# A change to a kernel

A Trainium2 kernel in raw Bass. Each change is traced through the code before it is run; then its result is given, and at the end why.

## The inputs

From the reference program:

~~~python
kernel_name = 'mk_conv_preact_d2_conv_nchw16_35c695'
~~~

The reference program's inputs, by name, type and shape:

~~~text
x: float32 [8, 16, 512, 512]
L0_conv_w_fft_real: float32 [16, 16, 3, 3, 3]
L0_conv_w_fft_imag: float32 [16, 16, 3, 3, 3]
L0_conv_rot_w: float32 [3, 16]
L0_conv_rot_b: float32 [3]
L0_conv_bn_gamma: float32 [3]
L0_conv_bn_beta: float32 [3]
L1_conv_weight: float32 [16, 16, 3, 3]
~~~

## The kernel

This version passes the check below. Parts that the changes do not touch are left out, as marked.

~~~python
from contextlib import ExitStack
import concourse.bass as bass
from concourse import mybir
F32 = mybir.dt.float32
F16 = mybir.dt.float16
ALU = mybir.AluOpType
ACT = mybir.ActivationFunctionType
AX = mybir.AxisListType
B, C, H, W = 8, 16, 512, 512
P = 128
NPIX = H * W
GROUP = 2
K3 = 27
PITCH = W // 2 + 1
TROWS = H // 4 + 1
FOUT = TROWS * PITCH
FIN = (TROWS + 1) * PITCH + 1
BANK = 512
CB = 3
CH = CB * BANK
NFULL = FOUT // CH
NCH = NFULL + 1
TAIL = FOUT - NFULL * CH
TWIN = FIN - NFULL * CH
ROWS_CH = 6
NS = 4
RING = NS * CH
STEPS = 2 * NCH
LAG = 3
BNLAG = 4
LEAD = 8
GN_EPS, BN_EPS = 1e-5, 1e-5
YS = 16.0
WS = 64.0
PXP = NPIX // P
ACHUNK = 4096
NACH = PXP * C // ACHUNK
ASLOTS = 4
_COLS = [("mask_g", 128), ("fold", 16), ("gm", 128), ("rep", 128), ("pair", 16), ("id16", 16),
         ("ones", 128), ("id0", 256), ("id1", 256), ("pmask", 2), ("row0", 1), ("rown", 1),
         ("u", 9), ("v", 9), ("cm", 4), ("sm", 3)]
COL = {}
# ... lines 43 to 46 left out
NCONST = _at
def conv_program(nc, x_pix, x_tiles, wf, rotw, small, w1band, consts, out):
    ctx = ExitStack()
    with ctx:
        def sb(name, shape, dt=F32):
            return ctx.enter_context(nc.sbuf_tensor(name, shape, dt))
        def sem(name):
            return ctx.enter_context(nc.semaphore(name))
        img = sb("img", [P, LEAD + FIN + 1])
        xy = sb("xy", [P, NS, CH])
        nat = sb("nat", [P, 2, RING + 2], F16)
        shf = sb("shf", [P, 2, 2, CH + 2], F16)
        wc = sb("wc", [P, 2, 2, 2, 2, 64], F16)
        cst = sb("cst", [P, NCONST])
        w32 = sb("w32", [P, 256])
        w132 = sb("w132", [P, 256])
        wtmp = sb("wtmp", [P, 256])
        stats = sb("stats", [P, (CB * NFULL + 2) * 6])
        gnp = sb("gnp", [P, 3, B])
        cur = sb("cur", [P, 2, 3])
# ... lines 67 to 73 left out
        zerof = sb("zerof", [P, PITCH])
        ps = ctx.enter_context(nc.psum_tensor("ps", [P, 8, 512], F32))
        taps = nc.dram_tensor("taps_scratch", [B, C, 5, 5, C], F32).ap()
        bands = nc.dram_tensor("bands_scratch", [B, P, 256], F32).ap()
        apix = img[:, 0:ASLOTS * ACHUNK].rearrange("p (s n) -> p s n", s=ASLOTS)
        o = ASLOTS * ACHUNK
# ... lines 80 to 92 left out
        def c(name, parts=P):
            a, z = COL[name]
            return cst[0:parts, a:z]
# ... lines 96 to 106 left out
        dve_step = sem("dve_step")
        x_in = [sem(f"x_in{s}") for s in range(NS)]
        w_in = sem("w_in")
        y_ready = sem("y_ready")
        hi_ready = sem("hi_ready")
        lo_ready = sem("lo_ready")
        shf_in = [sem(f"shf_in{s}") for s in range(2)]
        w_ready = sem("w_ready")
        pe_done = sem("pe_done")
        evac_done = sem("evac_done")
# ... lines 117 to 120 left out
        out_done = [sem(f"out_done{s}") for s in range(2)]
        y_raw = sem("y_raw")
        lo_part = sem("lo_part")
        row_done = sem("row_done")
        col_done = sem("col_done")
        passed = sem("passed")
        def hold(eng, signal, value):
            eng.wait_ge(signal, value)
            eng.sem_inc(passed, 1)
        block = ctx.enter_context(nc.Block())
        def step(b, layer, n):
            return b * STEPS + layer * NCH + n
        def ring(layer, r):
            return (layer * NCH + r) % NS
        def shf_count(b, layer, i, r):
            s = ring(layer, r)
            rounds = b * (STEPS // NS) + (layer * NCH) // NS + i + ((layer * NCH) % NS + r) // NS
            return rounds * (64 if s % 2 == 0 else 80) + (32, 32, 64, 80)[s]
        HALF = NCH // 2
        @block.sync
        def _(sp):
            for dst, src in ((cst[:, :], consts), (rw[:, :], rotw), (smallp[:, :], small),
                             (wfs[:, :], wf), (w132[:, :], w1band)):
                sp.dma_start(dst, src).then_inc(const_in, 16)
            with sp.Fori(0, B) as b:
                with sp.Fori(0, NACH // ASLOTS) as jj:
# ... lines 147 to 152 left out
            hold(sp, zve, Z_ZPAD)
# ... lines 154 to 161 left out
            for half in range(2):
                for r in range(2):
                    for ci in range(2):
                        g = ((half * 2 + r) * 2 + ci) * C
                        for kind in range(2):
                            row = 2 * (half if kind == 0 else 1 - half) + r
                            for dj in range(2):
                                cc = 2 * dj + ci
                                for a in range(2):
                                    m = ((kind * 2 + dj) * 2 + a) * 32
                                    src = taps[:, :, row + a, cc:cc + 2, :].rearrange("b c q o -> c b (q o)")
                                    sp.dma_start(band0[g:g + C, :, m:m + 32], src).then_inc(zdma, 16)
                                    n += 1
            hold(sp, zdma, 16 * n)
            sp.dma_start(bands.rearrange("b p m -> p b m"), band0).then_inc(zdma, 16)
            hold(sp, zdma, 16 * (n + 1))
            def load_x(b, i, r, width=CH):
                n = i * NS + r
                hold(sp, lo_ready, step(b, 0, n) + 1)
                sp.dma_start(xy[:, r, 0:width], x_tiles[b, :, bass.ds(n * CH, width)]).then_inc(x_in[r], 16)
            def make_shifted(t, layer, r, last=False):
                hold(sp, lo_ready, t + (5 if last else 6))
                hold(sp, pe_done, t + 3)
                s = ring(layer, r)
                q, base, width = s % 2, s * CH, (TAIL if last else CH) + 1
                sp.dma_start(shf[64:128, q, :, 0:width], nat[64:128, :, base:base + width]).then_inc(shf_in[q], 16)
                cuts = [0, width] if s < NS - 1 else [0, min(CH - PITCH, width // 2 if last else CH), width]
                for a, z in zip(cuts[:-1], cuts[1:]):
                    src = (base + PITCH + a) % RING
                    sp.dma_start(shf[0:64, q, :, a:z], nat[0:64, :, src:src + z - a]).then_inc(shf_in[q], 16)
            def store(b, i, r, width=CH):
                n = i * 2 + r
                hold(sp, evac_done, step(b, 1, n) + 9)
                hold(sp, out_done[r], 16 * (b * HALF + i + HALF))
                sp.dma_start(out[b, :, bass.ds(n * CH, width)], img[:, bass.ds(LEAD + n * CH, width)]
                             ).then_inc(out_done[r], 16)
            def store_late(b, k):
                n = NCH - 4 + k
                store(b, n // 2, n % 2, TAIL if n == NFULL else CH)
            with sp.Fori(0, B) as b:
                t0 = step(b, 0, 0)
                for n in range(NS):
                    load_x(b, 0, n)
                hold(sp, w_ready, 2 * b + 1)
                sp.dma_start(w32[:, :], bands[b]).then_inc(w_in, 16)
                for n in range(NS):
                    load_x(b, 1, n)
                    with sp.If(b > 0):
                        store_late(nc.s_assert_within(b - 1, 0, B - 1, skip_runtime_bounds_check_because="b > 0 here"), n)
                    make_shifted(t0 + n, 0, n)
                with sp.Fori(1, 4) as i:
                    for r in range(NS):
                        load_x(b, i + 1, r)
                        make_shifted(t0 + i * NS + r, 0, r)
                load_x(b, 5, 0)
                make_shifted(t0 + 16, 0, 0)
                load_x(b, 5, 1, TWIN)
                for n in range(17, NCH):
                    make_shifted(t0 + n, 0, n % NS, last=(n == NFULL))
                t1 = step(b, 1, 0)
                for n in range(NS):
                    make_shifted(t1 + n, 1, n)
                with sp.Fori(1, 5) as i:
                    for r in range(NS):
                        make_shifted(t1 + i * NS + r, 1, r)
                        store(b, i * 2 + r // 2 - 2, r % 2)
                make_shifted(t1 + 20, 1, 0)
                store(b, 8, 0)
                make_shifted(t1 + 21, 1, 1, last=True)
                store(b, 8, 1)
            for k in range(4):
                store_late(B - 1, k)
            for r in range(2):
                sp.wait_ge(out_done[r], 16 * (B + 1) * HALF)
        @block.tensor
        def _(pe):
            pe.sem_inc(a_gram, ASLOTS)
            pe.sem_inc(pe_done, 4)
            pe.wait_ge(a_zero, 1)
            with pe.Fori(0, B // 2) as bb:
                for h in range(2):
                    b = bb * 2 + h
                    acc = ps[:, h, 0:P]
                    pe.wait_ge(a_mask, b + 1)
                    nc.tensor.matmul(acc, zerof[:, 0:P], zerof[:, 0:P], start=True, stop=False)
                    with pe.Fori(0, NACH // ASLOTS) as jj:
                        for s in range(ASLOTS):
                            pe.wait_ge(a_in[s], 16 * (b * (NACH // ASLOTS) + jj + 1))
                            for q in range(ACHUNK // P):
                                blk = apix[:, s, q * P:(q + 1) * P]
                                mm = nc.tensor.matmul(acc, blk, blk, start=False, stop=False)
                            mm.then_inc(a_gram, 1)
                    nc.tensor.matmul(acc, zerof[:, 0:P], zerof[:, 0:P], start=False, stop=True).then_inc(zpe, 1)
            done = B
            def mm(out_, lhs, rhs, last=True):
                m = nc.tensor.matmul(out_, lhs, rhs, start=True, stop=True)
                if last:
                    m.then_inc(zpe, 1)
            pe.wait_ge(const_in, 16 * 5)
            pe.wait_ge(zve, Z_SUMS)
            for h in range(2):
                mm(ps[0:C, 2 + h, 0:512], c("fold"), gmask[:, 4 * h:4 * h + 4, :].rearrange("p b q -> p (b q)"), False)
            for b in range(B):
                mm(ps[0:C, 4, b:b + 1], sumc[:, b, :], c("ones")[:, 0:1], b == B - 1)
            pe.wait_ge(zve, Z_MOM)
            mm(ps[0:C, 4, 16:32], c("pair", C), zc[0:C, 0:16])
            pe.wait_ge(zve, Z_WA)
            for b in range(B):
                mm(ps[0:C, 4, 64 + 3 * b:67 + 3 * b], gram[:, b, :], zc[0:C, 72 + 3 * b:75 + 3 * b], b == B - 1)
            pe.wait_ge(zve, Z_FORMS)
            mm(ps[:, 5, 0:72], c("ones", C), zc[0:C, 96:168], False)
            mm(ps[:, 5, 128:152], c("rep", C), zc[0:C, 40:64])
            pe.wait_ge(zve, Z_T)
            mm(ps[0:9 * B, 6, 0:256], zt[:, :], wfs[:, :])
            def chunk(b, layer, i, r, width=CH, last=False):
                n = i * NS + r
                t = step(b, layer, n)
                s = ring(layer, r)
                pe.wait_ge(lo_ready, t + (5 if last else 6))
                pe.wait_ge(evac_done, t + 7)
                pe.wait_ge(shf_in[s % 2], shf_count(b, layer, i, r))
                for q in range((width + BANK - 1) // BANK):
                    w = min(BANK, width - q * BANK)
                    k = 0
                    for whl, xhl in ((0, 0), (1, 0), (0, 1)):
                        for dj in range(2):
                            for kind in range(2):
                                at_ = q * BANK + dj
                                tiles = shf[:, s % 2, xhl, at_:at_ + w] if kind else \
                                    nat[:, xhl, s * CH + at_:s * CH + at_ + w]
                                done = nc.tensor.matmul(
                                    ps[64 * kind:64 * kind + 64, CB * (s % 2) + q, 0:w],
                                    wc[:, layer, whl, kind, dj, :], tiles, start=(k == 0), stop=(k == 5))
                            k += 1
                done.then_inc(pe_done, 1)
            with pe.Fori(0, B) as b:
                for layer in range(2):
                    if layer == 1:
                        pe.wait_ge(st_in, b + 1)
                        nc.tensor.matmul(ps[:, 6, 0:2], c("gm"), sm[:, 2:4], start=True, stop=True).then_inc(st_pe, 1)
                    hold(pe, w_ready, 2 * b + layer + 2)
                    with pe.Fori(0, 5) as i:
                        for r in range(NS):
                            chunk(b, layer, i, r)
                    chunk(b, layer, 5, 0)
                    chunk(b, layer, 5, 1, TAIL, last=True)
        @block.scalar
        def _(act):
            act.sem_inc(evac_done, 8)
            act.wait_ge(zve, Z_VAR)
            nc.scalar.activation(zc[0:C, 64:72], zc[0:C, 32:40], ACT.Sqrt).then_inc(zac, 1)
            act.wait_ge(zve, Z_BNVAR)
            nc.scalar.activation(zc[:, 176:179], zc[:, 172:175], ACT.Sqrt).then_inc(zac, 1)
            act.wait_ge(zve, Z_ANGLE)
            nc.scalar.activation(zc[:, 232:240], zc[:, 224:232], ACT.Tanh).then_inc(zac, 1)
            act.wait_ge(zve, Z_COSARG)
            nc.scalar.activation(zc[:, 248:256], zc[:, 240:248], ACT.Sin).then_inc(zac, 1)
            act.wait_ge(zve, Z_PHASE)
            nc.scalar.activation(zc[:, 272:288], zc[:, 256:272], ACT.Sin).then_inc(zac, 1)
            def round_hi(b, layer, i, r, width=CH):
                t = step(b, layer, i * NS + r)
                s = ring(layer, r)
                act.wait_ge(y_ready, t + 1)
                act.wait_ge(pe_done, t + 1)
                nc.scalar.activation(nat[:, 0, s * CH:s * CH + width], xy[:, s, 0:width], ACT.Identity
                                     ).then_inc(hi_ready, 1)
            def evacuate(b, layer, i, r, width=CH):
                n = i * 2 + r
                t = step(b, layer, n)
                if layer == 0:
                    act.wait_ge(out_done[r], 16 * (b * HALF + i + 1))
                act.wait_ge(pe_done, t + 5)
                banks = ps[:, CB * r:CB * r + CB, :].rearrange("p a b -> p (a b)")
                nc.scalar.activation(img[:, bass.ds(LEAD + n * CH, width)], banks[:, 0:width], ACT.Identity,
                                     bias=cur[:, layer, 0:1], scale=1.0 / (YS * WS)).then_inc(evac_done, 1)
            def evacuate_n(b, layer, n):
                evacuate(b, layer, n // 2, n % 2, TAIL if n == NFULL else CH)
            with act.Fori(0, B) as b:
                for layer in range(2):
                    for n in range(NS):
                        round_hi(b, layer, 0, n)
                        if n >= LAG:
                            evacuate_n(b, layer, n - LAG)
                        elif layer == 0:
                            with act.If(b > 0):
                                evacuate_n(nc.s_assert_within(b - 1, 0, B - 1, skip_runtime_bounds_check_because="b > 0 here"),
                                           1, NCH - LAG + n)
                    with act.Fori(1, 5) as i:
                        for r in range(NS):
                            round_hi(b, layer, i, r)
                            evacuate(b, layer, i * 2 + (r + 1) // 2 - 2, (r + 1) % 2)
                    for n in (20, 21):
                        round_hi(b, layer, 5, n % NS, TWIN if n == NFULL else CH)
                        evacuate_n(b, layer, n - LAG)
                    if layer == 0:
                        for n in range(NCH - LAG, NCH):
                            evacuate_n(b, 0, n)
                        act.wait_ge(st_var, b + 1)
                        nc.scalar.activation(sm[:, 8:9], sm[:, 7:8], ACT.Sqrt).then_inc(st_std, 1)
            for n in range(NCH - LAG, NCH):
                evacuate_n(B - 1, 1, n)
        @block.vector
        def _(ve):
            V = nc.vector
            ve.sem_inc(a_sum, ASLOTS)
            ve.sem_inc(a_mask, 2)
            ve.sem_inc(lo_ready, 4)
            ve.sem_inc(w_ready, 1)
            ve.sem_inc(out_done[0], 16 * HALF)
            ve.sem_inc(out_done[1], 16 * HALF)
            V.memset(zero[:, :], 0.0)
            V.memset(zerof[:, :], 0.0).then_inc(a_zero, 1)
            V.memset(img[:, LEAD + FOUT:], 0.0).then_inc(dve_step, 1)
            ve.wait_ge(const_in, 16 * 5)
            with ve.Fori(0, B // 2) as bb:
                for h in range(2):
                    b = bb * 2 + h
                    with ve.Fori(0, NACH // ASLOTS) as jj:
                        for s in range(ASLOTS):
                            ve.wait_ge(a_in[s], 16 * (b * (NACH // ASLOTS) + jj + 1))
                            V.tensor_reduce(psums[:, b, bass.ds(jj * ASLOTS + s, 1), :].rearrange("p j c -> p (j c)"),
                                            apix[:, s, :].rearrange("p (k c) -> p c k", c=C),
# ... lines 384 to 387 left out
            count = [0]
            def link(ins):
                count[0] += 1
                ins.then_inc(zve, 1)
                ve.wait_ge(zve, count[0])
                return count[0]
            pe_steps = [B]
            act_steps = [0]
            def after_pe():
                pe_steps[0] += 1
                ve.wait_ge(zpe, pe_steps[0])
            def after_act():
                act_steps[0] += 1
                ve.wait_ge(zac, act_steps[0])
            def at(k, n):
                assert k == n, (k, n)
# ... lines 404 to 425 left out
            def newton(inv, std, var, tmp):
                link(V.reciprocal(inv, std))
                link(V.tensor_tensor(tmp, inv, inv, ALU.mult))
                link(V.tensor_tensor(tmp, tmp, var, ALU.mult))
                link(V.tensor_scalar(tmp, tmp, -0.5, 1.5, ALU.mult, ALU.add))
                link(V.tensor_tensor(inv, inv, tmp, ALU.mult))
# ... lines 432 to 452 left out
            def bo(a):
                return a.rearrange("p (b o) -> p b o", o=3)
            def ob(a):
                return a.rearrange("p (b o) -> p o b", o=3)
# ... lines 457 to 513 left out
            at(link(V.tensor_copy(tapsb, ps[0:9 * B, 6, 0:256])), Z_TAPS)
            V.tensor_scalar(w132[:, :], w132[:, :], WS, None, ALU.mult).then_inc(dve_step, 1)
            ve.wait_ge(dve_step, 2)
            PER_IMAGE = 1 + 2 + 2 + 4 + 2 + 7 + 2
            mark = [0]
            def chain(ins, b):
                mark[0] += 1
                ins.then_inc(dve_step, 1)
                ve.wait_ge(dve_step, b * PER_IMAGE + mark[0] + 2)
            def weights(b, layer, w):
                chain(V.scalar_tensor_tensor(wtmp[:, :], c("id0" if layer == 0 else "id1"), cur[:, layer, 2:3], w,
                                             ALU.mult, ALU.add), b)
                hi = wc[:, layer, 0].rearrange("p a b m -> p (a b m)")
                lo = wc[:, layer, 1].rearrange("p a b m -> p (a b m)")
                chain(V.tensor_copy(hi, wtmp[:, :]), b)
                V.tensor_tensor(lo, wtmp[:, :], hi, ALU.subtract).then_inc(w_ready, 1)
            def normalize(dst, src, layer):
                return V.tensor_scalar(dst, src, cur[:, layer, 0:1], cur[:, layer, 1:2], ALU.subtract, ALU.mult)
            def split_lo(b, layer, i, r, width=CH):
                t = step(b, layer, i * NS + r)
                s = ring(layer, r)
                ve.wait_ge(hi_ready, t + 1)
                lo = V.tensor_tensor(nat[:, 1, s * CH:s * CH + width], xy[:, s, 0:width],
                                     nat[:, 0, s * CH:s * CH + width], ALU.subtract)
                if s == 0:
                    lo.then_inc(lo_part, 1)
                    ve.wait_ge(lo_part, b * 11 + layer * 6 + i + 1)
                    V.tensor_copy(nat[:, :, RING:RING + 1], nat[:, :, 0:1]).then_inc(lo_ready, 1)
                else:
                    lo.then_inc(lo_ready, 1)
            def y0(b, i, r, first=False, last=False):
                n = i * NS + r
                width, rows = (TWIN, 5) if last else (CH, ROWS_CH)
                ve.wait_ge(x_in[r], 16 * (b * (6 if r < 2 else 5) + i + 1))
                normalize(xy[:, r, 0:width], xy[:, r, 0:width], 0).then_inc(y_raw, 1)
                ve.wait_ge(y_raw, b * NCH + n + 1)
                if first:
                    V.tensor_copy(xy[:, r, 1:PITCH], zerof[:, 1:PITCH])
                if last:
                    V.tensor_copy(xy[:, r, TAIL + 1:TAIL + PITCH], zerof[:, 1:PITCH])
                edge = xy[:, r, bass.ds(n * (ROWS_CH * PITCH - CH), (rows - 1) * PITCH + 1)]
                V.tensor_copy(edge[:, 0:(rows - 1) * PITCH + 1:PITCH], zero[:, 0:rows]).then_inc(y_ready, 1)
            def mask_row(b, first):
                at_ = LEAD + (0 if first else FOUT - PITCH)
                V.tensor_scalar(img[:, at_:at_ + PITCH], img[:, at_:at_ + PITCH],
                                c("row0" if first else "rown"), None, ALU.mult).then_inc(row_done, 1)
                hold(ve, row_done, 2 * b + (1 if first else 2))
            def sum_x1(b, n, last=False):
                width, rows = (TAIL, 4) if last else (CH, ROWS_CH)
                ve.wait_ge(evac_done, step(b, 0, n) + 9)
                if last:
                    mask_row(b, False)
                pairs = img[:, bass.ds(LEAD - 1 + n * (ROWS_CH * PITCH), rows * PITCH)].rearrange(
                    "p (k s) -> p k s", s=PITCH)[:, :, 0:2]
                V.tensor_tensor(pairs, pairs, c("pmask").unsqueeze(1).to_broadcast([P, rows, 2]),
                                ALU.mult).then_inc(col_done, 1)
                ve.wait_ge(col_done, b * NCH + n + 1)
                for k in range((width + BANK - 1) // BANK):
                    w = min(BANK, width - BANK * k)
                    ins = V.bn_stats(stats[:, bass.ds((n * CB + k) * 6, 6)],
                                     img[:, bass.ds(LEAD + n * CH + BANK * k, w)])
                return ins
            def y1(b, i, r, width=CH):
                n = i * NS + r
                s = ring(1, r)
                ve.wait_ge(lo_ready, step(b, 1, n) + 1)
                normalize(xy[:, s, 0:width], img[:, bass.ds(LEAD + n * CH, width)], 1).then_inc(y_ready, 1)
            with ve.Fori(0, B) as b:
                mark[0] = 0
                chain(V.tensor_copy(cur[:, 0, :], gnp[:, :, bass.ds(b, 1)].rearrange("p f b -> p (f b)")), b)
                y0(b, 0, 0, first=True)
                y0(b, 0, 1)
                split_lo(b, 0, 0, 0)
                ve.wait_ge(w_in, 16 * (b + 1))
                weights(b, 0, w32[:, :])
                split_lo(b, 0, 0, 1)
                for n in (2, 3):
                    y0(b, 0, n)
                    split_lo(b, 0, 0, n)
                ve.wait_ge(evac_done, step(b, 0, 0) + 9)
                mask_row(b, True)
                with ve.Fori(1, 5) as i:
                    for r in range(NS):
                        y0(b, i, r)
                        sum_x1(b, (i - 1) * NS + r)
                        split_lo(b, 0, i, r)
                y0(b, 5, 0)
                sum_x1(b, 16)
                split_lo(b, 0, 5, 0)
                y0(b, 5, 1, last=True)
                sum_x1(b, 17)
                split_lo(b, 0, 5, 1, TWIN)
                for n in range(18, NFULL):
                    sum_x1(b, n)
                mark[0] += 1
                sum_x1(b, NFULL, last=True).then_inc(dve_step, 1)
# ... lines 610 to 635 left out
                weights(b, 1, w132[:, :])
                per_image = mark[0]
                for n in range(1, 3):
                    y1(b, 0, n + 1)
                    split_lo(b, 1, 0, n)
                y1(b, 1, 0)
                split_lo(b, 1, 0, 3)
                with ve.Fori(1, 5) as i:
                    for r in range(NS):
                        y1(b, i + (r + 1) // NS, (r + 1) % NS)
                        split_lo(b, 1, i, r)
                y1(b, 5, 1, TWIN)
                split_lo(b, 1, 5, 0)
                split_lo(b, 1, 5, 1, TWIN)
            assert per_image == PER_IMAGE, (per_image, PER_IMAGE)
Z_ZPAD = 1
Z_SUMS = 2
Z_MOM = Z_SUMS + 4 + 16
Z_VAR = Z_MOM + 4
Z_WA = Z_VAR + 5 + 3 + 3
Z_FORMS = Z_WA + 1 + 6 + 1
Z_BNVAR = Z_FORMS + 2 + 2 + 3 + 2 + 3 + 2 + 2
Z_ANGLE = Z_BNVAR + 5 + 1 + 3 + 1
Z_COSARG = Z_ANGLE + 1
Z_PHASE = Z_COSARG + 2
Z_T = Z_PHASE + 10 + 6 + 18
Z_TAPS = Z_T + 1
def constants():
    import numpy as np
    k = np.zeros((P, NCONST), np.float32)
    def put(name, a):
        lo, hi = COL[name]
        a = np.asarray(a, np.float32)
        k[0:a.shape[0], lo:hi] = a.reshape(a.shape[0], hi - lo)
# ... lines 670 to 681 left out
    for kind in range(2):
# ... lines 683 to 702 left out
    put("cm", np.tile(np.abs(fs)[:, None] == np.arange(4), (2, 1)))
    put("sm", np.tile((np.abs(fs)[:, None] == np.arange(1, 4)) * np.sign(fs)[:, None], (2, 1)))
# ... lines 705 to 710 left out
    rows = np.zeros((B, 4, 2, C, TROWS + 1, PITCH), np.float32)
# ... lines 712 to 732 left out
def kernel(x, L0_conv_w_fft_real, L0_conv_w_fft_imag, L0_conv_rot_w, L0_conv_rot_b, L0_conv_bn_gamma,
# ... lines 734 to 740 left out
    args = [nc.dram_tensor(name, a.shape, F32, kind="ExternalInput").ap() for name, a in arrays.items()]
    out = nc.dram_tensor("out", (B, P, FOUT), F32, kind="ExternalOutput").ap()
# ... lines 743 to 747 left out
~~~

## The check

Each version is built for the chip and then run in the instruction-level simulator with its race detector on. The run must end, and the outputs must be finite and agree with the reference within bounds. A version can fail by a data race, a semaphore race, a deadlock, NaN or inf, wrong values, a read of memory that it has not written, or a refusal by the build. The simulator fills memory that was never written with NaN and refuses most reads of bytes that still belong to an earlier tile. The race detector takes semaphore waits and drains, with what follows from them, as order. Queue order serves between TensorE's matmuls and transposes, except in the row-tile case below; on another engine it does not order a compute instruction's write after an earlier compute instruction's read, whatever the distance. It also counts as data races, when nothing orders them, two engines on one PSUM bank and 32-partition quadrant, reads included; two matmuls from different row tiles of one tiling mode into one bank and quadrant; and two Pool instructions in which different Q7 cores both read or both write the same 16 partitions, the cores being counted from each operand's start partition. A wait on an engine's compute instruction covers its earlier compute instructions. Most reads of SBUF or PSUM bytes last written under another tensor's name are refused, padding included.

## Change 1, to the kernel above

~~~diff
--- before.py
+++ after.py
@@ -16,18 +16,22 @@
 FOUT = TROWS * PITCH
 FIN = (TROWS + 1) * PITCH + 1
 BANK = 512
-CB = 3
+CB = 2
 CH = CB * BANK
 NFULL = FOUT // CH
 NCH = NFULL + 1
 TAIL = FOUT - NFULL * CH
 TWIN = FIN - NFULL * CH
-ROWS_CH = 6
-NS = 4
+ROWS_CH = 4
+NS = 6
 RING = NS * CH
+NP = 3
 STEPS = 2 * NCH
-LAG = 3
-BNLAG = 4
+THIRD = NCH // NP
+AHEAD = 5
+LAG = 5
+SUM_LAG = 7
+PRIMED = 8
 LEAD = 8
 GN_EPS, BN_EPS = 1e-5, 1e-5
 YS = 16.0
@@ -53,9 +57,8 @@
         def sem(name):
             return ctx.enter_context(nc.semaphore(name))
         img = sb("img", [P, LEAD + FIN + 1])
-        xy = sb("xy", [P, NS, CH])
         nat = sb("nat", [P, 2, RING + 2], F16)
-        shf = sb("shf", [P, 2, 2, CH + 2], F16)
+        shf = sb("shf", [P, NS, 2, CH + 2], F16)
         wc = sb("wc", [P, 2, 2, 2, 2, 64], F16)
         cst = sb("cst", [P, NCONST])
         w32 = sb("w32", [P, 256])
@@ -75,8 +78,9 @@
         ps = ctx.enter_context(nc.psum_tensor("ps", [P, 8, 512], F32))
         taps = nc.dram_tensor("taps_scratch", [B, C, 5, 5, C], F32).ap()
         bands = nc.dram_tensor("bands_scratch", [B, P, 256], F32).ap()
-        apix = img[:, 0:ASLOTS * ACHUNK].rearrange("p (s n) -> p s n", s=ASLOTS)
-        o = ASLOTS * ACHUNK
+        o = LEAD + AHEAD * CH
+        apix = img[:, o:o + ASLOTS * ACHUNK].rearrange("p (s n) -> p s n", s=ASLOTS)
+        o += ASLOTS * ACHUNK
         psums = img[:, o:o + B * NACH * C].rearrange("p (b j c) -> p b j c", b=B, j=NACH)
         o += B * NACH * C
         gmask = img[:, o:o + B * P].rearrange("p (b q) -> p b q", b=B)
@@ -110,7 +114,7 @@
         y_ready = sem("y_ready")
         hi_ready = sem("hi_ready")
         lo_ready = sem("lo_ready")
-        shf_in = [sem(f"shf_in{s}") for s in range(2)]
+        shf_in = [sem(f"shf_in{s}") for s in range(NS)]
         w_ready = sem("w_ready")
         pe_done = sem("pe_done")
         evac_done = sem("evac_done")
@@ -118,7 +122,7 @@
         st_pe = sem("st_pe")
         st_var = sem("st_var")
         st_std = sem("st_std")
-        out_done = [sem(f"out_done{s}") for s in range(2)]
+        out_done = [sem(f"out_done{s}") for s in range(NP)]
         y_raw = sem("y_raw")
         lo_part = sem("lo_part")
         row_done = sem("row_done")
@@ -128,15 +132,16 @@
             eng.wait_ge(signal, value)
             eng.sem_inc(passed, 1)
         block = ctx.enter_context(nc.Block())
-        def step(b, layer, n):
-            return b * STEPS + layer * NCH + n
+        def step(b, layer, i, r):
+            return b * STEPS + layer * NCH + i * NS + r
         def ring(layer, r):
             return (layer * NCH + r) % NS
-        def shf_count(b, layer, i, r):
-            s = ring(layer, r)
-            rounds = b * (STEPS // NS) + (layer * NCH) // NS + i + ((layer * NCH) % NS + r) // NS
-            return rounds * (64 if s % 2 == 0 else 80) + (32, 32, 64, 80)[s]
-        HALF = NCH // 2
+        def rounds(b, layer, i, r):
+            return b * (STEPS // NS) + i + (layer * NCH + r) // NS
+        def width_of(n):
+            return TAIL if n == NFULL else CH
+        def first_of(b):
+            return nc.s_assert_within(b - 1, 0, B - 1, skip_runtime_bounds_check_because="b > 0 here")
         @block.sync
         def _(sp):
             for dst, src in ((cst[:, :], consts), (rw[:, :], rotw), (smallp[:, :], small),
@@ -150,6 +155,9 @@
                         hold(sp, a_sum, k + 1)
                         sp.dma_start(apix[:, s, :], x_pix[b, :, bass.ds((jj * ASLOTS + s) * ACHUNK, ACHUNK)]
                                      ).then_inc(a_in[s], 16)
+            for n in range(AHEAD):
+                sp.dma_start(img[:, LEAD + n * CH:LEAD + (n + 1) * CH], x_tiles[0, :, n * CH:(n + 1) * CH]
+                             ).then_inc(x_in[n], 16)
             hold(sp, zve, Z_ZPAD)
             sp.dma_start(taps.rearrange("b c p q o -> (b c) (p q o)"), zpad).then_inc(zdma, 16)
             hold(sp, zdma, 16)
@@ -176,67 +184,70 @@
             sp.dma_start(bands.rearrange("b p m -> p b m"), band0).then_inc(zdma, 16)
             hold(sp, zdma, 16 * (n + 1))
             def load_x(b, i, r, width=CH):
+                hold(sp, out_done[r % NP], 16 * (b * THIRD + i * 2 + r // NP + 1))
                 n = i * NS + r
-                hold(sp, lo_ready, step(b, 0, n) + 1)
-                sp.dma_start(xy[:, r, 0:width], x_tiles[b, :, bass.ds(n * CH, width)]).then_inc(x_in[r], 16)
-            def make_shifted(t, layer, r, last=False):
-                hold(sp, lo_ready, t + (5 if last else 6))
-                hold(sp, pe_done, t + 3)
+                sp.dma_start(img[:, bass.ds(LEAD + n * CH, width)], x_tiles[b, :, bass.ds(n * CH, width)]
+                             ).then_inc(x_in[r % NS], 16)
+            def make_shifted(b, layer, i, r, last=False):
+                hold(sp, lo_ready, step(b, layer, i, r) + (1 if last else 2))
                 s = ring(layer, r)
-                q, base, width = s % 2, s * CH, (TAIL if last else CH) + 1
-                sp.dma_start(shf[64:128, q, :, 0:width], nat[64:128, :, base:base + width]).then_inc(shf_in[q], 16)
+                base, width = s * CH, (TAIL if last else CH) + 1
+                sp.dma_start(shf[64:128, s, :, 0:width], nat[64:128, :, base:base + width]).then_inc(shf_in[s], 16)
                 cuts = [0, width] if s < NS - 1 else [0, min(CH - PITCH, width // 2 if last else CH), width]
                 for a, z in zip(cuts[:-1], cuts[1:]):
                     src = (base + PITCH + a) % RING
-                    sp.dma_start(shf[0:64, q, :, a:z], nat[0:64, :, src:src + z - a]).then_inc(shf_in[q], 16)
+                    sp.dma_start(shf[0:64, s, :, a:z], nat[0:64, :, src:src + z - a]).then_inc(shf_in[s], 16)
             def store(b, i, r, width=CH):
-                n = i * 2 + r
-                hold(sp, evac_done, step(b, 1, n) + 9)
-                hold(sp, out_done[r], 16 * (b * HALF + i + HALF))
+                hold(sp, evac_done, step(b, 1, i, r) + 1 + PRIMED)
+                hold(sp, out_done[r % NP], 16 * (b * THIRD + i * 2 + r // NP + THIRD))
+                n = i * NS + r
                 sp.dma_start(out[b, :, bass.ds(n * CH, width)], img[:, bass.ds(LEAD + n * CH, width)]
-                             ).then_inc(out_done[r], 16)
+                             ).then_inc(out_done[r % NP], 16)
             def store_late(b, k):
-                n = NCH - 4 + k
-                store(b, n // 2, n % 2, TAIL if n == NFULL else CH)
+                n = NCH - LAG + k
+                store(b, 0, n, width_of(n))
             with sp.Fori(0, B) as b:
-                t0 = step(b, 0, 0)
-                for n in range(NS):
-                    load_x(b, 0, n)
                 hold(sp, w_ready, 2 * b + 1)
                 sp.dma_start(w32[:, :], bands[b]).then_inc(w_in, 16)
+                with sp.If(b > 0):
+                    for n in range(AHEAD):
+                        load_x(first_of(b) + 1, 0, n)
                 for n in range(NS):
-                    load_x(b, 1, n)
                     with sp.If(b > 0):
-                        store_late(nc.s_assert_within(b - 1, 0, B - 1, skip_runtime_bounds_check_because="b > 0 here"), n)
-                    make_shifted(t0 + n, 0, n)
+                        if n < LAG:
+                            store_late(first_of(b), n)
+                    load_x(b, 0, n + AHEAD)
+                    make_shifted(b, 0, 0, n)
                 with sp.Fori(1, 4) as i:
                     for r in range(NS):
-                        load_x(b, i + 1, r)
-                        make_shifted(t0 + i * NS + r, 0, r)
-                load_x(b, 5, 0)
-                make_shifted(t0 + 16, 0, 0)
-                load_x(b, 5, 1, TWIN)
-                for n in range(17, NCH):
-                    make_shifted(t0 + n, 0, n % NS, last=(n == NFULL))
-                t1 = step(b, 1, 0)
+                        load_x(b, i, r + AHEAD)
+                        make_shifted(b, 0, i, r)
+                for n in range(24, NCH):
+                    if n + AHEAD < NCH:
+                        load_x(b, 0, n + AHEAD, CH if n + AHEAD < NFULL else TWIN)
+                    make_shifted(b, 0, 0, n, last=(n == NFULL))
                 for n in range(NS):
-                    make_shifted(t1 + n, 1, n)
+                    make_shifted(b, 1, 0, n)
+                    if n >= LAG:
+                        store(b, 0, n - LAG)
                 with sp.Fori(1, 5) as i:
                     for r in range(NS):
-                        make_shifted(t1 + i * NS + r, 1, r)
-                        store(b, i * 2 + r // 2 - 2, r % 2)
-                make_shifted(t1 + 20, 1, 0)
-                store(b, 8, 0)
-                make_shifted(t1 + 21, 1, 1, last=True)
-                store(b, 8, 1)
-            for k in range(4):
+                        make_shifted(b, 1, i, r)
+                        if r >= LAG:
+                            store(b, i, r - LAG)
+                        else:
+                            store(b, i - 1, r + NS - LAG)
+                for n in range(30, NCH):
+                    make_shifted(b, 1, 0, n, last=(n == NFULL))
+                    store(b, 0, n - LAG)
+            for k in range(LAG):
                 store_late(B - 1, k)
-            for r in range(2):
-                sp.wait_ge(out_done[r], 16 * (B + 1) * HALF)
+            for r in range(NP):
+                sp.wait_ge(out_done[r], 16 * (B + 1) * THIRD)
         @block.tensor
         def _(pe):
             pe.sem_inc(a_gram, ASLOTS)
-            pe.sem_inc(pe_done, 4)
+            pe.sem_inc(pe_done, NS)
             pe.wait_ge(a_zero, 1)
             with pe.Fori(0, B // 2) as bb:
                 for h in range(2):
@@ -274,12 +285,11 @@
             pe.wait_ge(zve, Z_T)
             mm(ps[0:9 * B, 6, 0:256], zt[:, :], wfs[:, :])
             def chunk(b, layer, i, r, width=CH, last=False):
-                n = i * NS + r
-                t = step(b, layer, n)
+                t = step(b, layer, i, r)
                 s = ring(layer, r)
-                pe.wait_ge(lo_ready, t + (5 if last else 6))
-                pe.wait_ge(evac_done, t + 7)
-                pe.wait_ge(shf_in[s % 2], shf_count(b, layer, i, r))
+                pe.wait_ge(lo_ready, t + (1 if last else 2))
+                pe.wait_ge(evac_done, t + 1 - NP + PRIMED)
+                pe.wait_ge(shf_in[s], (48 if s == NS - 1 else 32) * (rounds(b, layer, i, r) + 1))
                 for q in range((width + BANK - 1) // BANK):
                     w = min(BANK, width - q * BANK)
                     k = 0
@@ -287,10 +297,10 @@
                         for dj in range(2):
                             for kind in range(2):
                                 at_ = q * BANK + dj
-                                tiles = shf[:, s % 2, xhl, at_:at_ + w] if kind else \
+                                tiles = shf[:, s, xhl, at_:at_ + w] if kind else \
                                     nat[:, xhl, s * CH + at_:s * CH + at_ + w]
                                 done = nc.tensor.matmul(
-                                    ps[64 * kind:64 * kind + 64, CB * (s % 2) + q, 0:w],
+                                    ps[64 * kind:64 * kind + 64, CB * (s % NP) + q, 0:w],
                                     wc[:, layer, whl, kind, dj, :], tiles, start=(k == 0), stop=(k == 5))
                             k += 1
                 done.then_inc(pe_done, 1)
@@ -303,11 +313,11 @@
                     with pe.Fori(0, 5) as i:
                         for r in range(NS):
                             chunk(b, layer, i, r)
-                    chunk(b, layer, 5, 0)
-                    chunk(b, layer, 5, 1, TAIL, last=True)
+                    for n in range(30, NCH):
+                        chunk(b, layer, 0, n, width_of(n), last=(n == NFULL))
         @block.scalar
         def _(act):
-            act.sem_inc(evac_done, 8)
+            act.sem_inc(evac_done, PRIMED)
             act.wait_ge(zve, Z_VAR)
             nc.scalar.activation(zc[0:C, 64:72], zc[0:C, 32:40], ACT.Sqrt).then_inc(zac, 1)
             act.wait_ge(zve, Z_BNVAR)
@@ -319,59 +329,57 @@
             act.wait_ge(zve, Z_PHASE)
             nc.scalar.activation(zc[:, 272:288], zc[:, 256:272], ACT.Sin).then_inc(zac, 1)
             def round_hi(b, layer, i, r, width=CH):
-                t = step(b, layer, i * NS + r)
+                t = step(b, layer, i, r)
                 s = ring(layer, r)
                 act.wait_ge(y_ready, t + 1)
-                act.wait_ge(pe_done, t + 1)
-                nc.scalar.activation(nat[:, 0, s * CH:s * CH + width], xy[:, s, 0:width], ACT.Identity
+                hold(act, pe_done, t + 1)
+                nc.scalar.activation(nat[:, 0, s * CH:s * CH + width],
+                                     img[:, bass.ds(LEAD + (i * NS + r) * CH, width)], ACT.Identity
                                      ).then_inc(hi_ready, 1)
             def evacuate(b, layer, i, r, width=CH):
-                n = i * 2 + r
-                t = step(b, layer, n)
-                if layer == 0:
-                    act.wait_ge(out_done[r], 16 * (b * HALF + i + 1))
-                act.wait_ge(pe_done, t + 5)
-                banks = ps[:, CB * r:CB * r + CB, :].rearrange("p a b -> p (a b)")
-                nc.scalar.activation(img[:, bass.ds(LEAD + n * CH, width)], banks[:, 0:width], ACT.Identity,
-                                     bias=cur[:, layer, 0:1], scale=1.0 / (YS * WS)).then_inc(evac_done, 1)
-            def evacuate_n(b, layer, n):
-                evacuate(b, layer, n // 2, n % 2, TAIL if n == NFULL else CH)
+                hold(act, pe_done, step(b, layer, i, r) + 1 + NS)
+                at_ = CB * (ring(layer, r) % NP)
+                banks = ps[:, at_:at_ + CB, :].rearrange("p a b -> p (a b)")
+                nc.scalar.activation(img[:, bass.ds(LEAD + (i * NS + r) * CH, width)], banks[:, 0:width],
+                                     ACT.Identity, bias=cur[:, layer, 0:1], scale=1.0 / (YS * WS)
+                                     ).then_inc(evac_done, 1)
             with act.Fori(0, B) as b:
                 for layer in range(2):
                     for n in range(NS):
                         round_hi(b, layer, 0, n)
                         if n >= LAG:
-                            evacuate_n(b, layer, n - LAG)
+                            evacuate(b, layer, 0, n - LAG)
                         elif layer == 0:
                             with act.If(b > 0):
-                                evacuate_n(nc.s_assert_within(b - 1, 0, B - 1, skip_runtime_bounds_check_because="b > 0 here"),
-                                           1, NCH - LAG + n)
+                                evacuate(first_of(b), 1, 0, NCH - LAG + n, width_of(NCH - LAG + n))
                     with act.Fori(1, 5) as i:
                         for r in range(NS):
                             round_hi(b, layer, i, r)
-                            evacuate(b, layer, i * 2 + (r + 1) // 2 - 2, (r + 1) % 2)
-                    for n in (20, 21):
-                        round_hi(b, layer, 5, n % NS, TWIN if n == NFULL else CH)
-                        evacuate_n(b, layer, n - LAG)
+                            if r >= LAG:
+                                evacuate(b, layer, i, r - LAG)
+                            else:
+                                evacuate(b, layer, i - 1, r + NS - LAG)
+                    for n in range(30, NCH):
+                        round_hi(b, layer, 0, n, TWIN if n == NFULL else CH)
+                        evacuate(b, layer, 0, n - LAG)
                     if layer == 0:
                         for n in range(NCH - LAG, NCH):
-                            evacuate_n(b, 0, n)
+                            evacuate(b, 0, 0, n, width_of(n))
                         act.wait_ge(st_var, b + 1)
                         nc.scalar.activation(sm[:, 8:9], sm[:, 7:8], ACT.Sqrt).then_inc(st_std, 1)
             for n in range(NCH - LAG, NCH):
-                evacuate_n(B - 1, 1, n)
+                evacuate(B - 1, 1, 0, n, width_of(n))
         @block.vector
         def _(ve):
             V = nc.vector
             ve.sem_inc(a_sum, ASLOTS)
             ve.sem_inc(a_mask, 2)
-            ve.sem_inc(lo_ready, 4)
             ve.sem_inc(w_ready, 1)
-            ve.sem_inc(out_done[0], 16 * HALF)
-            ve.sem_inc(out_done[1], 16 * HALF)
+            for r in range(NP):
+                ve.sem_inc(out_done[r], 16 * THIRD)
             V.memset(zero[:, :], 0.0)
             V.memset(zerof[:, :], 0.0).then_inc(a_zero, 1)
-            V.memset(img[:, LEAD + FOUT:], 0.0).then_inc(dve_step, 1)
+            V.memset(img[:, 0:LEAD], 0.0).then_inc(dve_step, 1)
             ve.wait_ge(const_in, 16 * 5)
             with ve.Fori(0, B // 2) as bb:
                 for h in range(2):
@@ -513,7 +521,6 @@
             after_pe()
             at(link(V.tensor_copy(tapsb, ps[0:9 * B, 6, 0:256])), Z_TAPS)
             V.tensor_scalar(w132[:, :], w132[:, :], WS, None, ALU.mult).then_inc(dve_step, 1)
-            ve.wait_ge(dve_step, 2)
             PER_IMAGE = 1 + 2 + 2 + 4 + 2 + 7 + 2
             mark = [0]
             def chain(ins, b):
@@ -530,43 +537,47 @@
             def normalize(dst, src, layer):
                 return V.tensor_scalar(dst, src, cur[:, layer, 0:1], cur[:, layer, 1:2], ALU.subtract, ALU.mult)
             def split_lo(b, layer, i, r, width=CH):
-                t = step(b, layer, i * NS + r)
                 s = ring(layer, r)
-                ve.wait_ge(hi_ready, t + 1)
-                lo = V.tensor_tensor(nat[:, 1, s * CH:s * CH + width], xy[:, s, 0:width],
+                ve.wait_ge(hi_ready, step(b, layer, i, r) + 1)
+                lo = V.tensor_tensor(nat[:, 1, s * CH:s * CH + width],
+                                     img[:, bass.ds(LEAD + (i * NS + r) * CH, width)],
                                      nat[:, 0, s * CH:s * CH + width], ALU.subtract)
                 if s == 0:
                     lo.then_inc(lo_part, 1)
-                    ve.wait_ge(lo_part, b * 11 + layer * 6 + i + 1)
+                    ve.wait_ge(lo_part, rounds(b, layer, i, r) + 1)
                     V.tensor_copy(nat[:, :, RING:RING + 1], nat[:, :, 0:1]).then_inc(lo_ready, 1)
                 else:
                     lo.then_inc(lo_ready, 1)
-            def y0(b, i, r, first=False, last=False):
+            def y0(b, i, r, width=CH):
+                ve.wait_ge(x_in[r % NS], 16 * (b * (6 if r % NS < 3 else 5) + i + r // NS + 1))
+                chunk = img[:, bass.ds(LEAD + (i * NS + r) * CH, width)]
+                normalize(chunk, chunk, 0).then_inc(y_raw, 1)
+            def zero_edge(b, i, r, last=False):
                 n = i * NS + r
-                width, rows = (TWIN, 5) if last else (CH, ROWS_CH)
-                ve.wait_ge(x_in[r], 16 * (b * (6 if r < 2 else 5) + i + 1))
-                normalize(xy[:, r, 0:width], xy[:, r, 0:width], 0).then_inc(y_raw, 1)
+                rows = 3 if last else ROWS_CH
                 ve.wait_ge(y_raw, b * NCH + n + 1)
-                if first:
-                    V.tensor_copy(xy[:, r, 1:PITCH], zerof[:, 1:PITCH])
+                if type(n) is int and n == 0:
+                    V.tensor_copy(img[:, LEAD + 1:LEAD + PITCH], zerof[:, 1:PITCH])
                 if last:
-                    V.tensor_copy(xy[:, r, TAIL + 1:TAIL + PITCH], zerof[:, 1:PITCH])
-                edge = xy[:, r, bass.ds(n * (ROWS_CH * PITCH - CH), (rows - 1) * PITCH + 1)]
+                    V.tensor_copy(img[:, LEAD + FOUT + 1:LEAD + FOUT + PITCH], zerof[:, 1:PITCH])
+                edge = img[:, bass.ds(LEAD + n * (ROWS_CH * PITCH), (rows - 1) * PITCH + 1)]
                 V.tensor_copy(edge[:, 0:(rows - 1) * PITCH + 1:PITCH], zero[:, 0:rows]).then_inc(y_ready, 1)
             def mask_row(b, first):
                 at_ = LEAD + (0 if first else FOUT - PITCH)
                 V.tensor_scalar(img[:, at_:at_ + PITCH], img[:, at_:at_ + PITCH],
                                 c("row0" if first else "rown"), None, ALU.mult).then_inc(row_done, 1)
                 hold(ve, row_done, 2 * b + (1 if first else 2))
-            def sum_x1(b, n, last=False):
-                width, rows = (TAIL, 4) if last else (CH, ROWS_CH)
-                ve.wait_ge(evac_done, step(b, 0, n) + 9)
+            def mask_columns(b, i, r, last=False):
+                ve.wait_ge(evac_done, step(b, 0, i, r) + 1 + PRIMED)
                 if last:
                     mask_row(b, False)
-                pairs = img[:, bass.ds(LEAD - 1 + n * (ROWS_CH * PITCH), rows * PITCH)].rearrange(
+                rows = 2 if last else ROWS_CH
+                pairs = img[:, bass.ds(LEAD - 1 + (i * NS + r) * (ROWS_CH * PITCH), rows * PITCH)].rearrange(
                     "p (k s) -> p k s", s=PITCH)[:, :, 0:2]
                 V.tensor_tensor(pairs, pairs, c("pmask").unsqueeze(1).to_broadcast([P, rows, 2]),
                                 ALU.mult).then_inc(col_done, 1)
+            def sum_x1(b, i, r, width=CH):
+                n = i * NS + r
                 ve.wait_ge(col_done, b * NCH + n + 1)
                 for k in range((width + BANK - 1) // BANK):
                     w = min(BANK, width - BANK * k)
@@ -574,39 +585,38 @@
                                      img[:, bass.ds(LEAD + n * CH + BANK * k, w)])
                 return ins
             def y1(b, i, r, width=CH):
-                n = i * NS + r
-                s = ring(1, r)
-                ve.wait_ge(lo_ready, step(b, 1, n) + 1)
-                normalize(xy[:, s, 0:width], img[:, bass.ds(LEAD + n * CH, width)], 1).then_inc(y_ready, 1)
+                chunk = img[:, bass.ds(LEAD + (i * NS + r) * CH, width)]
+                normalize(chunk, chunk, 1).then_inc(y_ready, 1)
+            def step0(b, i, r, last=False):
+                mask_columns(b, i, r - SUM_LAG)
+                y0(b, i, r, TWIN if last else CH)
+                sum_x1(b, i, r - SUM_LAG)
+                zero_edge(b, i, r, last)
+                split_lo(b, 0, i, r - 1)
             with ve.Fori(0, B) as b:
                 mark[0] = 0
                 chain(V.tensor_copy(cur[:, 0, :], gnp[:, :, bass.ds(b, 1)].rearrange("p f b -> p (f b)")), b)
-                y0(b, 0, 0, first=True)
-                y0(b, 0, 1)
-                split_lo(b, 0, 0, 0)
-                ve.wait_ge(w_in, 16 * (b + 1))
-                weights(b, 0, w32[:, :])
-                split_lo(b, 0, 0, 1)
-                for n in (2, 3):
+                for n in range(SUM_LAG):
                     y0(b, 0, n)
-                    split_lo(b, 0, 0, n)
-                ve.wait_ge(evac_done, step(b, 0, 0) + 9)
+                    if n > 0:
+                        split_lo(b, 0, 0, n - 1)
+                    zero_edge(b, 0, n)
+                    if n == 1:
+                        ve.wait_ge(w_in, 16 * (b + 1))
+                        weights(b, 0, w32[:, :])
+                ve.wait_ge(evac_done, step(b, 0, 0, 0) + 1 + PRIMED)
                 mask_row(b, True)
-                with ve.Fori(1, 5) as i:
-                    for r in range(NS):
-                        y0(b, i, r)
-                        sum_x1(b, (i - 1) * NS + r)
-                        split_lo(b, 0, i, r)
-                y0(b, 5, 0)
-                sum_x1(b, 16)
-                split_lo(b, 0, 5, 0)
-                y0(b, 5, 1, last=True)
-                sum_x1(b, 17)
-                split_lo(b, 0, 5, 1, TWIN)
-                for n in range(18, NFULL):
-                    sum_x1(b, n)
+                with ve.Fori(0, 4) as i:
+                    for r in range(SUM_LAG, SUM_LAG + NS):
+                        step0(b, i, r)
+                step0(b, 0, 31)
+                step0(b, 0, 32, last=True)
+                split_lo(b, 0, 0, NFULL, TWIN)
+                for n in range(NCH - SUM_LAG, NCH):
+                    mask_columns(b, 0, n, last=(n == NFULL))
+                    ins = sum_x1(b, 0, n, width_of(n))
                 mark[0] += 1
-                sum_x1(b, NFULL, last=True).then_inc(dve_step, 1)
+                ins.then_inc(dve_step, 1)
                 hold(ve, dve_step, b * PER_IMAGE + mark[0] + 2)
                 chain(V.bn_aggr(sm[:, 2:4], stats[:, :]), b)
                 V.scalar_tensor_tensor(sm[:, 3:4], sm[:, 2:3], sm[:, 2:3], sm[:, 3:4], ALU.mult, ALU.add
@@ -633,20 +643,21 @@
                 y1(b, 0, 0)
                 y1(b, 0, 1)
                 split_lo(b, 1, 0, 0)
+                y1(b, 0, 2)
+                split_lo(b, 1, 0, 1)
                 weights(b, 1, w132[:, :])
                 per_image = mark[0]
-                for n in range(1, 3):
+                for n in range(2, NS):
                     y1(b, 0, n + 1)
                     split_lo(b, 1, 0, n)
-                y1(b, 1, 0)
-                split_lo(b, 1, 0, 3)
                 with ve.Fori(1, 5) as i:
                     for r in range(NS):
-                        y1(b, i + (r + 1) // NS, (r + 1) % NS)
+                        y1(b, i, r + 1)
                         split_lo(b, 1, i, r)
-                y1(b, 5, 1, TWIN)
-                split_lo(b, 1, 5, 0)
-                split_lo(b, 1, 5, 1, TWIN)
+                for n in range(30, NCH):
+                    if n < NFULL:
+                        y1(b, 0, n + 1, TWIN if n + 1 == NFULL else CH)
+                    split_lo(b, 1, 0, n, TWIN if n == NFULL else CH)
             assert per_image == PER_IMAGE, (per_image, PER_IMAGE)
 Z_ZPAD = 1
 Z_SUMS = 2
~~~

### Trace

1. The hunks, in order.
 - Constants: `CB` 3→2, `ROWS_CH` 6→4, `NS` 4→6, `LAG` 3→5, with `NP`, `THIRD`, `AHEAD`, `SUM_LAG`, `PRIMED` new.
 - Buffers: `xy` is gone, `shf` has six slots, and `apix` moves up by `LEAD + AHEAD * CH`.
 - Semaphores: six `shf_in`, three `out_done`; `step`, `rounds`, `width_of` and `first_of` are new or rewritten.
 - Sync: early loads of five chunks into `img`; `load_x`, `make_shifted` and `store` rewritten.
 - Tensor: three PSUM groups of two banks; new wait values.
 - Scalar: reads and writes `img`; `hold` on `pe_done`.
 - Vector: the `lo_ready` priming, the memset of `img[:, LEAD + FOUT:]` and `ve.wait_ge(dve_step, 2)` go; `y0`, `zero_edge`, `mask_columns`, `sum_x1`, `y1` work in place.
 - Decisive lines left out: partly constants, kernel, lay_out, and the lines around the batch-norm chain.

2. Sizes. `PITCH` = 257, `TROWS` = 129, `FOUT` = 33153, `FIN` = 33411. With `CH` = 1024: `NFULL` = 32, `NCH` = 33, `TAIL` = 385, `TWIN` = 643, `RING` = 6144, `STEPS` = 66, `THIRD` = 11. Before: `CH` = 1536, `NFULL` = 21, `TAIL` = 897. Space: `xy` gives back 24576 bytes per partition and `shf` grows from 12304 to 24624, so SBUF use falls.

3. Do the early loads hit the setup scratch? They fill columns 8 to 5127, and `o = LEAD + AHEAD * CH` = 5128 starts `apix`. They are disjoint. Later loads follow `hold(sp, zdma, 16 * (n + 1))`, after the setup chain.

4. Can one `x_in` semaphore mix two loads? Chunk n+6 is issued after `make_shifted` of n, which holds `lo_ready` at t+2, so chunk n has already been consumed. Per image, residues 0 to 2 get six loads and the others five, as `6 if r % NS < 3 else 5` counts.

5. `img` reuse between images: `load_x(b, n)` waits for `16 * (b * 11 + n // 3 + 1)`. With priming 11 that is exactly the store of (b-1, n). Loads 0 to 4 precede the late stores 28 to 32 but need only early stores, so no cycle forms. The load of chunk 32, at n = 27, follows its late store.

6. Ring slots. Step 66 is divisible by 6, so `ring` agrees with t % 6; layer 1 starts at slot 3. `round_hi` waits `pe_done` ≥ t+1 with priming 6, so chunk t-6 is finished. Does the dropped `pe_done` hold in `make_shifted` expose `shf`? `lo_ready` for t follows `hi_ready`, which follows that ACT wait, so the old reader of the slot is done.

7. Shift counts: slot 5 always issues three DMAs, 48 per round, the others 32. The last chunk of layer 1 is t = 65, slot 5, cut at 193 and 386: still three. Its source ends at column 257+386 = 643, equal to `TWIN`.

8. PSUM: `evac_done` ≥ t+1-3+8 with priming 8 means chunk t-3 has left its two banks. Groups occupy banks 0 to 5, and the statistics matmul uses bank 6. The Trainium skill's PSUM page says two engines on one bank and quadrant collide; this wait separates them.

9. Is the row past `FOUT` initialised without the old memset? Chunk 32 loads 643 columns. `zero_edge` writes offsets 32896, 33153, 33410, and the copy covers 33154 to 33409, so the row is zero again for each image. Column `LEAD - 1` read by `pairs` at n = 0 is set by `V.memset(img[:, 0:LEAD], 0.0)`.

10. WAR on the vector queue: `y1` overwrites what `bn_stats` read, but `hold(ve, dve_step, ...)` waits on the last `bn_stats` first. The removed wait for 2 is subsumed by the first chain, which waits for 3.

11. Is every statistic read by `bn_aggr` written? The allocation is unchanged: `stats = sb("stats", [P, (CB * NFULL + 2) * 6])`. Before, 3·21+2 = 65 records; the tail of 897 needed two `bn_stats`, at 63 and 64, so all were filled. Now it is 2·32+2 = 66 records, 396 columns. Chunks 0 to 31 write records 0 to 63. Chunk 32 has width 385, and `range((width + BANK - 1) // BANK)` gives one trip: record 64 only.

12. Record 65, columns 390 to 395, has no writer in the printed lines. `chain(V.bn_aggr(sm[:, 2:4], stats[:, :]), b)` still takes all 396 columns. Never-written memory is NaN, so the mean and variance in `sm` become NaN in the first image. They go on through `c("gm")`, the square root and `cur[:, 1, :]` to layer 1. No later trip fills the record, as every image has the same 33 widths.

13. Does something stop the run earlier? Layer 0: `mask_columns(n-7)` needs the evacuation that ACT issues after `round_hi(n-2)`, whose input `zero_edge(n-2)` already provided; no cycle. `mask_row` follows evacuation 0, which needs chunk 5 only, with 0 to 6 already issued. The run reaches `bn_aggr`.

14. Weighing: waits, slots and banks all close. The one certain fault on every schedule is the extra statistics record. The forecast is NaN arising in the batch-norm aggregate; a refusal worded as a read of unwritten memory is the alternative name for the same defect.

Verdict before the run: it produces NaN or inf (chance of passing: 4 in 100).

### Result

The version read memory that it had not written, or went out of bounds.

~~~text
RuntimeError: Attempt to read data for sbuf tensor stats (id: 14) accessed memory that's partially uninitialized
~~~

## Trying a fix

Steps 11 and 12 found this fault. The message names `stats` as partially uninitialized: with `CB` 2 and `TAIL` 385, its 66 records get only 65 writes. The repair sizes the tensor by the trips that `sum_x1` makes for `TAIL`.

~~~diff
--- before.py
+++ after.py
@@ -65,5 +65,5 @@
         w132 = sb("w132", [P, 256])
         wtmp = sb("wtmp", [P, 256])
-        stats = sb("stats", [P, (CB * NFULL + 2) * 6])
+        stats = sb("stats", [P, (CB * NFULL + (TAIL + BANK - 1) // BANK) * 6])
         gnp = sb("gnp", [P, 3, B])
         cur = sb("cur", [P, 2, 3])
~~~

The tensor shrinks to 65 records, 390 columns, and chunks 0 to 32 write exactly records 0 to 64, so `bn_aggr` reads only written data. No instruction or semaphore count changes, and SBUF use falls slightly. The remaining risk is a second fault that the first hid: layer 1 in place, the late stores, the reuse of `img` by the next image, and the left-out lines that fill the padding. The waits printed for these close when counted. Chance of passing: 85 in 100.

The patched version passed the check.

The run confirms that the allocation was the fault and that the rest of change 1 passes with it mended; the patched version was not run on a chip. The patch cures the fault: each column that `bn_aggr` reads now has a writer. It adds no wait and gives up no part of the change. No other printed place has the same slip. The forecast's doubt about left-out lines did not come true in the simulator.

## Why change 1 failed

A buffer that is read whole needs as many records as its writers fill. The code sets that number: `CB` for each full chunk, plus the trips of the `bn_stats` loop for `TAIL`. Before the change `TAIL` was 897, which took two trips, so the fixed `+ 2` was exact.

A chip would be harmed too (not run): by the code, six columns that the kernel never set enter the aggregate, and the mean and variance depend on whatever SBUF held there.

The trace in hindsight. The place of the fault was right, but the predicted symptom was not. Steps 11 and 12 decided it.

Step 12 is false in "the mean and variance in `sm` become NaN": the read of `stats` was refused as partially uninitialized before any such result. Step 14 repeats this in "The forecast is NaN arising in the batch-norm aggregate"; the right event is the refused read, which that step gave only as an alternative name.

Recounted and sound: `FOUT` 33153, `TAIL` 385, `TWIN` 643, the store count with priming 11, three shift DMAs for slot 5, and PSUM groups in banks 0 to 5.

No second fault was named. The pass of the patched version, which differs from the failing one only in this allocation, bears out for the simulator what steps 3 to 10 and 13 concluded.

To carry over. When a change alters a chunk size, recount the records that the tail chunk writes against any buffer sized with a fixed tail constant and then read whole. A read of SBUF that takes in bytes never written can be refused, as here, before any NaN is computed.
